# A change to a kernel

A Trainium2 kernel in raw Bass. Each change is traced through the code before it is run; then its result is given, and at the end why.

## The inputs

The reference program's inputs, by name, type and shape:

~~~text
L0_attn_x: float32 [16, 512, 256]
L0_attn_Wq: float32 [256, 256]
L0_attn_Wkv_short: float32 [256, 512]
L0_attn_Wkv_long: float32 [256, 512]
L0_attn_Wo: float32 [256, 256]
L0_attn_mix_weight: float32 []
L0_attn_decay_factor: float32 []
L0_ffn_wf: float32 [256, 256]
L0_ffn_uf: float32 [256, 256]
L0_ffn_bf: float32 [256]
L0_ffn_wi: float32 [256, 256]
L0_ffn_ui: float32 [256, 256]
L0_ffn_bi: float32 [256]
L0_ffn_wc: float32 [256, 256]
L0_ffn_uc: float32 [256, 256]
L0_ffn_bc: float32 [256]
L0_ffn_wo: float32 [256, 256]
L0_ffn_uo: float32 [256, 256]
L0_ffn_bo: float32 [256]
L0_ffn_in_c: float32 [256]
~~~

## The kernel

This version passes the check below. Parts that the changes do not touch are left out, as marked.

~~~python
import concourse.bass as bass
from concourse import mybir
from concourse.alu_op_type import AluOpType as ALU
from contextlib import ExitStack
F32 = mybir.dt.float32
F32R = mybir.dt.float32r
BF16 = mybir.dt.bfloat16
ACT = mybir.ActivationFunctionType
B, L, H = 16, 512, 256
P = 128
NH = 16
HD = H // NH
TC = L // P
KC = H // P
GH = 4
GATES = 3
UNITS = 2 * NH // GH
SLOTS = UNITS * TC
RING = 4
AHEAD = 8
SCALE = 0.25
PAIRS = 3
GAP = P // (GH * TC)
LEAD = 3
BACK = 4
EPS = 1e-5
BIAS_ROW = 3 * HD
NB = 2 * (TC - 1) + 1
MAX_ROW = BIAS_ROW + NB
ROWS = MAX_ROW + 2
HALF = P // 2
TINY = 2.0 ** -20
VW = HD + 1
VHALF = 8 * VW + HD - 1
KQ_ORDER = [1, 0, 2, 4, 3, 5]
TASKS = {0: ("ot", 0, -1), 2: ("v", (4,), 0), 3: ("v", (5,), 0), 4: ("v", (6,), 0), 6: ("ot", 1, -1), 7: ("v", (7,), 0),
# ... lines 37 to 39 left out
XT_SLOT, XT_LOAD_SLOT = 4, 10
EARLY, FIRST_SLOT = 3, 20
LATER_PIECES = ((3, 4), (5, 6), (7,))
NORM_SLOT = 25
COUNT = {"v": 8, "ot": 2, "wo": 4, "kq": 6}
def exists(b):
    return not isinstance(b, int) or 0 <= b < B
def wait(eng, sem, b, per, k):
    value = b * per + k
    if isinstance(value, int) and value <= 0:
        return
    eng.wait_ge(sem, value)
def bodies(body):
    for b in range(-1, B + 1):
        body(b)
def turned(b, m):
    sums = (b, m - 1) if m else (b - 1, UNITS - 1)
    maxima = unit_of(b, m + 1)
    return sums if exists(sums[0]) else None, maxima if exists(maxima[0]) else None
def has_task(b, s):
    if s not in TASKS or b == -1 and s < FIRST_SLOT:
        return False
    kind, n, off = TASKS[s]
    return any(turned(b, n)) if kind == "turn" else exists(b + off)
def pair_of(b, s, i):
    return (4 * (b * SLOTS + s) + i) % PAIRS
def unit_of(b, u):
    return (b, u) if u < UNITS else (b + 1, u - UNITS)
def attention_phase(nc, shared, x, xT, x1, Wq, Wks, Wkl, Wo, mix, decay, wx, uc, gate_bias, wo, uo, bo, in_c, ident, tri, eye, qrows, krows, kab):
    ctx = ExitStack()
    with ctx:
        sb = lambda n, s, d=F32: ctx.enter_context(nc.sbuf_tensor(n, s, d))
        pb = lambda n, s: ctx.enter_context(nc.psum_tensor(n, s, F32))
        sem = lambda n: ctx.enter_context(nc.semaphore(n))
        w_hi, w_lo = sb("w_hi", [P, 4, KC, H], F32R), sb("w_lo", [P, 4, KC, H], F32R)
        wv_hi, wv_lo = sb("wv_hi", [P, KC, 2, 2, P], F32R), sb("wv_lo", [P, KC, 2, 2, P], F32R)
        probs, id_sb, x1_stored = shared.probs, shared.ident, shared.x1_stored
        xt_in = shared.x_step[:, :, :].rearrange("p c n -> p (c n)").rearrange("p (k n) -> p k n", k=KC)
        x_res = sb("x_res", [P, TC, H])
        xt_h, xt_l = ([sb(f"xt_{n}{i}", [P, KC, L], F32R) for i in range(2)] for n in "hl")
# ... lines 80 to 90 left out
        res = sb("res", [P, TC, H])
# ... lines 92 to 97 left out
        MIX, DECAY, EXPM, DENOM, LONG, SHORT, C, ABS, FAR, NEAR, LAM, INV, SIGN, R = (small[:, i:i + 1] for i in range(14))
        TMP = small[:, 14:15]
        kab_sb = sb("kab_sb", [ROWS - BIAS_ROW, 4])
        NR = ROWS - BIAS_ROW
# ... lines 102 to 111 left out
        work = pb("work", [P, L])
# ... lines 113 to 116 left out
        rows_set, setup, ones_set, exp_mix = map(sem, ("rows_set", "setup", "ones_set", "exp_mix"))
# ... lines 118 to 125 left out
        rden_done, osum_done, bn_done, mv_done = map(sem, ("rden_done", "osum_done", "bn_done", "mv_done"))
        ln_step, normed = map(sem, ("ln_step", "normed"))
        done = {n: sem(f"{n}_done") for n in (*COUNT, "pvt", "shift")}
        w_hi_done, w_lo_done, rows_made, scales = map(sem, ("w_hi_done", "w_lo_done", "rows_made", "scales"))
        N_ROWS, N_SCALES, N_SETUP = 4, 13, 2
# ... lines 131 to 136 left out
        def load_rows(eng, dst, part, half, pos, order, loaded):
            for h in range(GH):
                at = pos + HD * h
                for r, src in enumerate(order):
                    to = HALF * (h % 2) + HD * r
                    eng.dma_start(dst[to:to + HD, h // 2, :].bitcast(F32), src[at:at + HD, part, half, :].bitcast(F32)).then_inc(loaded, 16)
# ... lines 143 to 161 left out
            def projected(b, n):
                if isinstance(b, int):
                    wait(sp, done["kq"], b, 6, KQ_ORDER.index(n) + 1)
            def load_k(b, u):
                if exists(b):
                    g, att = u // 2, u % 2
                    projected(b, 3 * (g // 2) + 2 * att)
                    wait(sp, b_full, b, 2 * SLOTS, 8 * (u - RING + 1))
                    load_rows(sp, k_op[u % RING], 2 * att, g // 2, 64 * (g % 2), (kq_h, kq_l, kq_h), k_loaded[u % RING])
            def load_q(b, g):
                if exists(b):
                    projected(b, 3 * (g // 2) + 1)
                    wait(sp, b_full, b, 2 * SLOTS, 2 * (8 * g - 14))
                    load_rows(sp, q_op[g], 1, g // 2, 64 * (g % 2), (kq_h, kq_h, kq_l), q_loaded[g])
# ... lines 176 to 207 left out
        def _(pool):
            for n, value in ((0, EPS), (1, -0.5), (2, -1.0)):
                pool.memset(consts[:, n, :], value).then_inc(ln_step, 1)
            pool.wait_ge(ln_step, 3)
            pool.memset(nmr[:, :], 0.0).then_inc(x1_stored, 16)
            def body(b):
                def add_attentions(bb, n):
                    wait(pool, done["pvt"], bb, UNITS, UNITS // 2 * (n + 1))
                    o = [a[:, :, NH // 2 * n:NH // 2 * (n + 1), :].rearrange("p t h d -> p t (h d)") for a in o_att]
                    pool.tensor_tensor(o_sum[:, :, P * n:P * n + P], o[0], o[1], ALU.add).then_inc(osum_done, 1)
                bb = b - 1
                if exists(bb):
                    add_attentions(bb, 1)
                if b >= 0 and exists(b + 1):
                    wait(pool, xt_hi, b + 1, 1, 1)
                    pool.tensor_tensor(xt_l[(b + 1) % 2][:, :, :], xt_in, xt_h[(b + 1) % 2][:, :, :].bitcast(F32),
                                       ALU.subtract).then_inc(xt_lo, 1)
                if exists(b):
                    add_attentions(b, 0)
                if exists(bb):
                    wait(pool, mv_done, bb, TC, TC)
                    pool.tensor_tensor(veps[:, :], mv[:, :, 1], consts[:, 0, :], ALU.add).then_inc(ln_step, 1)
                    wait(pool, ln_step, bb, 4, 3 + 1)
                    pool.tensor_tensor(rstd[:, :], veps[:, :], consts[:, 1, :], ALU.pow).then_inc(ln_step, 1)
                    pool.tensor_tensor(nmr[:, :], mv[:, :, 0], consts[:, 2, :], ALU.mult).then_inc(ln_step, 1)
                    wait(pool, ln_step, bb, 4, 3 + 3)
                    pool.tensor_tensor(nmr[:, :], nmr[:, :], rstd[:, :], ALU.mult).then_inc(ln_step, 1)
            bodies(body)
# ... lines 236 to 242 left out
            def weight_hi(n):
                hi, _, value, factor = weights[n]
                if n == 2:
                    act.wait_ge(scales, N_SCALES)
                act.wait_ge(weights_in[min(n, 3)], 16 if n < 3 else 3 * 16)
                act.activation(hi, value, ACT.Copy, scale=factor).then_inc(w_hi_done, 1)
# ... lines 249 to 261 left out
            def exp_pair(b, s, hp):
                wait(act, b_full, b, 2 * SLOTS, 2 * s + hp + 1)
                wait(act, pv_full, b, SLOTS, s - 1)
                act.activation(probs[:, s % 2, 2 * hp:2 * hp + 2, :], pairs_ps[pair_of(b, s, 2 * hp)][:, :, :], ACT.Exp,
                               scale=LAM if s // 4 % 2 else 1.0).then_inc(exp_done, 1)
# ... lines 267 to 318 left out
        def _(dve):
            made = {rows_made: 0, scales: 0}
            def step(count, *instructions):
                for i in instructions:
                    i.then_inc(count, 1)
                made[count] += len(instructions)
                dve.wait_ge(count, made[count])
# ... lines 326 to 340 left out
            def rows_of_bias():
                step(rows_made, dve.tensor_scalar(rows_out[0:NR, L:2 * L], rows_in[0:NR, L:2 * L], kab_sb[:, 2:3], None, ALU.mult),
                     dve.tensor_copy(rows_out[0:NR, 0:L], rows_in[0:NR, 0:L]),
                     dve.tensor_copy(rows_h[0:NB, 0:L], rows_tmp[0:NB, 0:L]),
                     dve.memset(TMP, 0.0))
                assert made[rows_made] == N_ROWS
# ... lines 347 to 350 left out
            def weights_rest(pieces):
                for n in pieces:
                    hi, lo, value, factor = weights[n]
                    dve.wait_ge(w_hi_done, n + 1)
                    dve.scalar_tensor_tensor(lo, value, factor, hi.bitcast(F32), ALU.mult, ALU.subtract).then_inc(w_lo_done, 1)
            weights_rest((0,))
            dve.wait_ge(xt_hi, 1)
            dve.tensor_tensor(xt_l[0][:, :, :], xt_in, xt_h[0][:, :, :].bitcast(F32), ALU.subtract).then_inc(xt_lo, 1)
            weights_rest((1, 2))
            dve.wait_ge(rows_in_sem, 2 * 16)
            rows_of_bias()
            for i, n in enumerate(KQ_ORDER[:EARLY]):
                weights_rest(LATER_PIECES[i])
                dve.wait_ge(kq_hi, i + 1)
                dve.scalar_tensor_tensor(kq_l[:, n % 3, n // 3, :], early_bank(i), SCALE if n % 3 == 1 else 1.0,
                                         kq_h[:, n % 3, n // 3, :].bitcast(F32), ALU.mult, ALU.subtract).then_inc(done["kq"], 1)
            dve.wait_ge(others_in, 3 * 16)
            dve.tensor_scalar(tri_b[:, :, :, :], tri_sb[:, :, :, :], R, None, ALU.mult).then_inc(setup, 1)
            dve.tensor_copy(eye_b[:, :], eye_sb[:, :]).then_inc(setup, 1)
            def rest(dst, hi, sem_hi, kind, bb, n, scale):
                wait(dve, sem_hi, bb, COUNT[kind], n + 1)
                dve.scalar_tensor_tensor(dst, work[:, :], scale, hi.bitcast(F32), ALU.mult, ALU.subtract).then_inc(done[kind], 1)
            def turn(b, m):
                sums, maxima = turned(b, m)
                wait(dve, full["turn"], b, UNITS, m + 2)
                if maxima:
                    bb, u = maxima
                    wait(dve, shift_loaded[u % 2], bb, 16 * UNITS // 2, 16 * (u // 2))
                    dve.tensor_scalar(shift_rows[:, u % 2, :].rearrange("p (g e) -> p g e", e=GAP), turned_maxima, -1.0, None,
                                      ALU.mult).then_inc(done["shift"], 1)
                if sums:
                    bb, u = sums
# ... lines 383 to 388 left out
                    dve.tensor_tensor(o_att[att][:, :, GH * g:GH * g + GH, :], o[:, :, :, 0:HD],
                                      rden[:, att, :, :].unsqueeze(3).to_broadcast([P, TC, GH, HD]),
                                      ALU.mult).then_inc(done["pvt"], 1)
            def add_rows(bb, *chunks):
                first, past = chunks[0], chunks[-1] + 1
                wait(dve, full["wo"], bb, 4, past)
                wait(dve, res_loaded, bb, 16, 16)
                wait(dve, x1_stored, bb, 16, 16)
                at = H * (first % 2)
                dve.tensor_tensor(res[:, first:past, :], work[:, at:at + H * len(chunks)].rearrange("p (t n) -> p t n", n=H),
                                  x_res[:, first:past, :], ALU.add).then_inc(done["wo"], len(chunks))
                wait(dve, done["wo"], bb, 4, past)
                for t in chunks:
                    dve.bn_stats(stats[:, t, :], res[:, t, :]).then_inc(bn_done, 1)
            def body(b):
                for s in range(SLOTS):
                    if s == 22 and exists(b - 1):
                        wait(dve, bn_done, b - 1, TC, TC)
                    bb, u = unit_of(b, (s + AHEAD) // 4)
                    def reduce(hp, bb=bb, u=u, s=s):
                        if exists(bb):
                            wait(dve, a_full, bb, 8 * UNITS, 8 * u + 2 * (s % 4) + hp + 1)
                            dve.reduce_max(maxes[:, u % 2, :, hp, s % 4], pairs_ps[pair_of(b, s, 2 * hp + 1)][:, :, :],
                                           mybir.AxisListType.X).then_inc(a_reduced, 1)
# ... lines 413 to 426 left out
                    if s == 22 and exists(b - 1):
                        for t in range(TC):
                            dve.bn_aggr(mv[:, t, :], stats[:, t, :]).then_inc(mv_done, 1)
            bodies(body)
        @block.tensor
        def _(pe):
            def three(out, lhs, rhs, ks=range(KC)):
                last = None
                for k in ks:
                    for a, c in ((0, 0), (1, 0), (0, 1)):
                        last = pe.matmul(out, lhs(a, k), rhs(c, k), start=(k == 0 and a + c == 0), stop=(k == KC - 1 and c == 1))
                return last
            def diagonal(bank, which, h, chunk, last):
                at = HALF * (h % 2)
                for half in range(2):
                    yield pe.matmul(bank[:, P * chunk + HALF * half:P * chunk + HALF * half + HALF], tri_b[at:at + HALF, which, half, :],
                                    eye_b[at:at + HALF, :], start=False, stop=last and half == 1)
# ... lines 444 to 459 left out
            def scores_for_max(b, s, hp):
# ... lines 461 to 464 left out
                if c == 0 and hp == 0:
                    wait(pe, k_loaded[u % RING], bb, 384, 192 * (u // RING + 1))
                    wait(pe, q_loaded[u // 2], bb, 192, 192)
                    if isinstance(bb, int) and bb == 0 and u == 0:
                        pe.wait_ge(others_in, 3 * 16)
                        pe.wait_ge(done["kq"], EARLY)
                        pe.wait_ge(rows_set, 16 * 4 * RING)
                        pe.wait_ge(setup, N_SETUP)
                        pe.wait_ge(ones_set, 1)
                if exists(b):
                    wait(pe, exp_done, b, 2 * SLOTS, 2 * s + hp)
# ... lines 476 to 481 left out
                return last, banks
            def diagonals(banks, which, c):
                for pair in zip(*(diagonal(banks[:, j, :], which, j, c, True) for j in range(2))):
                    last = pair[1]
                return last
# ... lines 487 to 501 left out
            def weigh(b, s):
# ... lines 503 to 505 left out
                if c == 0:
                    wait(pe, pv_copied, b, UNITS, u)
                    if u in (0, UNITS // 2):
                        wait(pe, done["v"], b, 8, 4 if u == 0 else 8)
                for h in range(GH):
                    at = VW * (GH * (g % 2) + h)
# ... lines 512 to 514 left out
            def project(out, n, xt, ks):
                w, cols = (1, 0, 2)[n % 3], n // 3
                return three(out, lambda a, k: (w_hi, w_lo)[a][:, w, k, P * cols:P * cols + P], lambda a, k: xt[a][:, k, :], ks)
            def work_free(b, s):
                for back in range(1, SLOTS + 1):
                    at, ob = (s - back, b) if s >= back else (s - back + SLOTS, b - 1)
                    if has_task(ob, at):
                        kind, n, off = TASKS[at]
                        if kind == "turn":
                            sums, maxima = turned(ob, n)
                            if sums:
                                wait(pe, done["pvt"], sums[0], UNITS, sums[1] + 1)
                            if maxima:
                                wait(pe, done["shift"], maxima[0], UNITS, maxima[1] + 1)
                        elif kind == "kq":
                            if n[1]:
                                wait(pe, done["kq"], ob + off, 6, KQ_ORDER.index(n[0]) + 1)
                        else:
                            wait(pe, done[kind], ob + off, COUNT[kind], (n if kind == "ot" else n[-1]) + 1)
                        break
            def work_task(b, s):
# ... lines 536 to 558 left out
                if kind == "wo":
                    wait(pe, done["ot"], bb, 2, 2)
                    for t in n:
                        at = H * (t % 2)
# ... lines 563 to 574 left out
            def body(b):
                for s in range(SLOTS):
                    scores(b, s, 0)
                    if has_task(b, s):
                        work_task(b, s)
                    scores(b, s, 1)
                    bb, ss = (b, s - 1) if s else (b - 1, SLOTS - 1)
                    if exists(bb):
                        weigh(bb, ss)
            pe.wait_ge(xt_lo, 1)
            for i, n in enumerate(KQ_ORDER[:EARLY]):
                pe.wait_ge(w_lo_done, (2, 1, 3)[n])
                project(early_bank(i), n, (xt_h[0], xt_l[0]), range(KC)).then_inc(full["kq"], 1)
            bodies(body)
class Shared:
    def __init__(self, nc, ctx):
        sb = lambda n, s: ctx.enter_context(nc.sbuf_tensor(n, s, F32))
        sem = lambda n: ctx.enter_context(nc.semaphore(n))
        self.ident = sb("ident_sb", [P, P])
        self.x_step = sb("x_step", [P, TC, H])
        self.bias_in, self.c_in, self.bo_row = sb("bias_in", [P, GATES, KC]), sb("c_in", [P, KC]), sb("bo_row", [P, H])
# ... lines 596 to 602 left out
def recurrence_phase(nc, shared, x1, out):
    T = B
    ctx = ExitStack()
    with ctx:
        sb = lambda n, s, d=F32: ctx.enter_context(nc.sbuf_tensor(n, s, d))
        pb = lambda n, s: ctx.enter_context(nc.psum_tensor(n, s, F32))
        sem = lambda n: ctx.enter_context(nc.semaphore(n))
        wx_h, wx_l = sb("wx_h", [P, GATES, KC, H], F32R), sb("wx_l", [P, GATES, KC, H], F32R)
        uc_h, uc_l = sb("uc_h", [P, GATES, KC, H], F32R), sb("uc_l", [P, GATES, KC, H], F32R)
        wo_h, wo_l = sb("wo_h", [P, 2, KC, H], F32R), sb("wo_l", [P, 2, KC, H], F32R)
        hpre = sb("hpre", [P, T, TC, H])
        x_step, id_sb, x_in, bias_in = shared.x_step, shared.ident, shared.x_in, shared.bias_in
        xt_h, xt_l = sb("xs_h", [P, KC, L], F32R), sb("xs_l", [P, KC, L], F32R)
        act_out = sb("act_out", [P, KC, GATES, L])
        state, keep, gain = sb("state", [P, KC, L]), sb("keep", [P, KC, L]), sb("gain", [P, KC, L])
        s_h, s_l = sb("s_h", [P, KC, L], F32R), sb("s_l", [P, KC, L], F32R)
        bias, c_out = sb("bias", [P, GATES, KC]), sb("c_out", [P, TC, H])
        x_back, summed = sb("x_back", [P, BACK, TC, H]), sb("summed", [P, BACK, TC, H])
        stats, mv = sb("stats2", [P, BACK, TC, 6]), sb("mv2", [P, BACK, TC, 2])
        veps, rstd, nmr = (sb(n, [P, BACK, TC]) for n in ("veps2", "rstd2", "nmr2"))
        consts, fence = sb("consts2", [P, 3, TC]), sb("fence", [P, 1])
        gate_ps = [pb(f"gate_ps{i}", [P, L]) for i in range(GATES * KC)]
        work = [pb(f"work2_{i}", [P, L]) for i in range(2)]
        w_hi, w_lo, biased, state_set, state_hi_set, xs_full, xs_hi, xs_lo = map(sem, (
            "w2_hi_done", "w2_lo_done", "biased", "state_set", "state_hi_set", "xs_full", "xs_hi", "xs_lo"))
        hp_full, hp_done, gate_full, gate_done, kept, gained, s_done, s_hi, s_lo = map(sem, (
            "hp_full", "hp_done", "gate_full", "gate_done", "kept", "gained", "s_done", "s_hi_done", "s_lo_done"))
        co_full, co_done, pool_added, dve_added, tanh_done, sum_done, bn_done, mv_done, ln_step, normed = map(sem, (
            "co_full", "co_done", "pool_added", "dve_added", "tanh_done", "sum_done", "bn2_done", "mv2_done", "ln2_step", "normed2"))
        in_back = [sem(f"in_back{i}") for i in range(BACK)]
        stored = [sem(f"stored{i}") for i in range(BACK)]
        pieces = ((shared.output_in, 2, wo_h[:, 0, :, :], wo_l[:, 0, :, :], shared.stage_o[:, 0, :, :], 1.0),
# ... lines 635 to 639 left out
        def rounds(eng, round_of_steps):
            round_of_steps(0, True, False)
            with eng.Fori(1, T // BACK - 1) as r:
                round_of_steps(r, False, False)
            round_of_steps(T // BACK - 1, False, True)
        @block.sync
        def _(sp):
            sp.wait_ge(shared.x1_stored, 16 + 16 * B)
            for t in range(BACK):
                sp.dma_start(x_back[:, t, :, :], tokens(x1[t])).then_inc(in_back[t], 16)
            for t in range(T):
                if t + BACK < T:
                    sp.wait_ge(sum_done, t + 1)
                    sp.dma_start(x_back[:, t % BACK, :, :], tokens(x1[t + BACK])).then_inc(in_back[t % BACK], 16)
                sp.wait_ge(normed, TC * (t + 1))
                sp.dma_start(tokens(out[t]), summed[:, t % BACK, :, :]).then_inc(stored[t % BACK], 16)
            for i in range(BACK):
                sp.wait_ge(stored[i], 16 * T // BACK)
        @block.gpsimd
        def _(pool):
            for n, value in ((0, EPS), (1, -0.5), (2, -1.0)):
                pool.memset(consts[:, n, :], value).then_inc(ln_step, 1)
            pool.wait_ge(ln_step, 3)
            pool.wait_ge(co_done, 2)
            pool.wait_ge(hp_done, 2 * T)
            def add_state(t):
                pool.tensor_tensor(hpre[:, t, 1:TC, :], hpre[:, t, 1:TC, :], c_out[:, 1:TC, :], ALU.add).then_inc(pool_added, 1)
            def scales(r, i, first):
                t = r * BACK + i
                if not first:
                    pool.wait_ge(normed, t * TC - (BACK - 1) * TC)
                pool.wait_ge(mv_done, t * TC + TC)
                pool.tensor_tensor(veps[:, i, :], mv[:, i, :, 1], consts[:, 0, :], ALU.add).then_inc(ln_step, 1)
                pool.wait_ge(ln_step, t * 4 + 3 + 1)
                pool.tensor_tensor(rstd[:, i, :], veps[:, i, :], consts[:, 1, :], ALU.pow).then_inc(ln_step, 1)
                pool.tensor_tensor(nmr[:, i, :], mv[:, i, :, 0], consts[:, 2, :], ALU.mult).then_inc(ln_step, 1)
                pool.wait_ge(ln_step, t * 4 + 3 + 3)
                pool.tensor_tensor(nmr[:, i, :], nmr[:, i, :], rstd[:, i, :], ALU.mult).then_inc(ln_step, 1)
            def round_of_steps(r, first, last):
                for i in range(BACK):
                    if i + LEAD < BACK or not last:
                        add_state(r * BACK + i + LEAD)
                    scales(r, i, first)
            for t in range(LEAD):
                add_state(t)
            rounds(pool, round_of_steps)
        @block.scalar
        def _(act):
            def weight_hi(n):
                loaded, loads, hi, _, value, factor = pieces[n]
                act.wait_ge(loaded, 16 * loads)
                act.activation(hi, value, ACT.Copy, scale=factor).then_inc(w_hi, 1)
            def gate(t, n):
                k, g = n // GATES, n % GATES
                act.wait_ge(gate_full, t * 6 + n + 1)
                act.activation(act_out[:, k, g, :], gate_ps[n][:, :], ACT.Tanh, bias=bias[:, g, k:k + 1],
                               scale=0.5 if g < 2 else 1.0).then_inc(gate_done, 1)
            def state_hi(t, k):
                act.wait_ge(s_done, t * 2 + k + 1)
                act.activation(s_h[:, k, :], state[:, k, :], ACT.Copy).then_inc(s_hi, 1)
            def step_hi(t, k):
                act.wait_ge(xs_full, t * 2 + k + 1)
                act.activation(xt_h[:, k, :], work[k][:, :], ACT.Copy).then_inc(xs_hi, 1)
            def keep_hpre(t):
                act.wait_ge(hp_full, t * 2 + 1)
                act.activation(hpre[:, t, 0:2, :], work[0][:, :].rearrange("p (c n) -> p c n", c=2), ACT.Copy).then_inc(hp_done, 1)
            def load_step(t):
                act.dma_start(x_step[:, :, :], tokens(x1[t])).then_inc(x_in, 16)
            act.wait_ge(shared.x1_stored, 16 + 16 * B)
            step_hi(0, 0)
            step_hi(0, 1)
# ... lines 711 to 718 left out
            load_step(2)
            act.wait_ge(biased, 2)
            def step(t, more, further, load):
                for n in range(5):
                    gate(t, n)
                state_hi(t, 0)
                gate(t, 5)
                state_hi(t, 1)
                if more:
                    keep_hpre(t + 1)
                if further:
                    step_hi(t + 2, 0)
                    step_hi(t + 2, 1)
                if load:
                    load_step(t + 3)
            with act.Fori(0, T - 3) as t:
                step(t, True, True, True)
            step(T - 3, True, True, False)
            step(T - 2, True, False, False)
            step(T - 1, False, False, False)
            def tanh_out(t):
                act.wait_ge(pool_added, t + 1)
                act.wait_ge(dve_added, t + 1)
                act.activation(hpre[:, t, :, :], hpre[:, t, :, :], ACT.Tanh).then_inc(tanh_done, 1)
            def normalise(r, i):
                t = r * BACK + i
                act.wait_ge(ln_step, t * 4 + 3 + 4)
                for c in range(TC):
                    act.activation(summed[:, i, c, :], summed[:, i, c, :], ACT.Identity, bias=nmr[:, i, c:c + 1],
                                   scale=rstd[:, i, c:c + 1]).then_inc(normed, 1)
            def round_of_steps(r, first, last):
                for i in range(BACK):
                    if i + LEAD < BACK or not last:
                        tanh_out(r * BACK + i + LEAD)
                    normalise(r, i)
            for t in range(LEAD):
                tanh_out(t)
            rounds(act, round_of_steps)
        @block.vector
        def _(dve):
            def weight_lo(n):
                _, _, hi, lo, value, factor = pieces[n]
                dve.wait_ge(w_hi, n + 1)
                dve.scalar_tensor_tensor(lo, value, factor, hi.bitcast(F32), ALU.mult, ALU.subtract).then_inc(w_lo, 1)
            def step_lo(t, k):
                dve.wait_ge(xs_hi, t * 2 + k + 1)
                dve.tensor_tensor(xt_l[:, k, :], work[k][:, :], xt_h[:, k, :].bitcast(F32), ALU.subtract).then_inc(xs_lo, 1)
            def keep_hpre(t):
                dve.wait_ge(hp_full, t * 2 + 2)
                dve.tensor_copy(hpre[:, t, 2:4, :], work[1][:, :].rearrange("p (c n) -> p c n", c=2)).then_inc(hp_done, 1)
            def keep_state(t, k):
                dve.wait_ge(gate_done, t * 6 + 3 * k + 1)
                dve.scalar_tensor_tensor(keep[:, k, :], act_out[:, k, 0, :], 1.0, state[:, k, :], ALU.add, ALU.mult).then_inc(kept, 1)
            def add_gain(t, k):
                dve.wait_ge(gate_done, t * 6 + 3 * k + 3)
                dve.scalar_tensor_tensor(gain[:, k, :], act_out[:, k, 1, :], 1.0, act_out[:, k, 2, :], ALU.add, ALU.mult).then_inc(gained, 1)
                dve.wait_ge(kept, t * 2 + k + 1)
                dve.wait_ge(gained, t * 2 + k + 1)
                dve.scalar_tensor_tensor(state[:, k, :], keep[:, k, :], 0.5, gain[:, k, :], ALU.mult, ALU.add).then_inc(s_done, 1)
            def state_lo(t, k):
                dve.wait_ge(s_hi, t * 2 + k + 1)
                dve.tensor_tensor(s_l[:, k, :], state[:, k, :], s_h[:, k, :].bitcast(F32), ALU.subtract).then_inc(s_lo, 1)
            dve.wait_ge(shared.x1_stored, 16 + 16 * B)
            dve.wait_ge(shared.params_in, 3 * 16)
            dve.memset(gain[:, 0, :], 2.0).then_inc(state_set, 1)
            dve.tensor_scalar(bias[:, 0:2, :], bias_in[:, 0:2, :], 0.5, None, ALU.mult).then_inc(biased, 1)
            dve.tensor_copy(bias[:, 2, :], bias_in[:, 2, :]).then_inc(biased, 1)
            step_lo(0, 0)
            step_lo(0, 1)
            weight_lo(0)
            weight_lo(1)
            keep_hpre(0)
            dve.wait_ge(state_set, 1)
            for k in range(KC):
                dve.tensor_scalar(state[:, k, :], gain[:, 0, :], shared.c_in[:, k:k + 1], None, ALU.mult).then_inc(state_set, 1)
            dve.wait_ge(state_set, 1 + KC)
            dve.tensor_copy(s_h[:, :, :], state[:, :, :]).then_inc(state_hi_set, 1)
            dve.wait_ge(state_hi_set, 1)
            for k in range(KC):
                dve.tensor_tensor(s_l[:, k, :], state[:, k, :], s_h[:, k, :].bitcast(F32), ALU.subtract).then_inc(s_lo, 1)
            weight_lo(2)
            weight_lo(3)
            step_lo(1, 0)
            step_lo(1, 1)
            def step(t, more, further):
                keep_state(t, 0)
                add_gain(t, 0)
                keep_state(t, 1)
                state_lo(t, 0)
                add_gain(t, 1)
                state_lo(t, 1)
                if more:
                    keep_hpre(t + 1)
                if further:
                    step_lo(t + 2, 0)
                    step_lo(t + 2, 1)
            with dve.Fori(0, T - 2) as t:
                step(t, True, True)
            step(T - 2, True, False)
            step(T - 1, False, False)
            for i in range(2):
                dve.wait_ge(co_full, i + 1)
                dve.tensor_tensor(c_out[:, 2 * i:2 * i + 2, :], work[i][:, :].rearrange("p (c n) -> p c n", c=2),
                                  shared.bo_row[:, :].unsqueeze(1).to_broadcast([P, 2, H]), ALU.add).then_inc(co_done, 1)
            dve.wait_ge(co_done, 2)
            dve.wait_ge(hp_done, 2 * T)
            def add_state(t):
                dve.tensor_tensor(hpre[:, t, 0, :], hpre[:, t, 0, :], c_out[:, 0, :], ALU.add).then_inc(dve_added, 1)
            def add_x(r, i, first):
                t = r * BACK + i
                dve.wait_ge(tanh_done, t + 1)
                dve.wait_ge(in_back[i], r * 16 + 16)
                if not first:
                    dve.wait_ge(stored[i], r * 16)
                dve.tensor_tensor(summed[:, i, :, :], x_back[:, i, :, :], hpre[:, t, :, :], ALU.add).then_inc(sum_done, 1)
            def round_of_steps(r, first, last):
                for i in range(BACK):
                    t = r * BACK + i
                    dve.wait_ge(sum_done, t + 1)
                    for c in range(TC):
                        dve.bn_stats(stats[:, i, c, :], summed[:, i, c, :]).then_inc(bn_done, 1)
                    if i + 1 < BACK:
                        add_x(r, i + 1, first)
                    elif not last:
                        add_x(r + 1, 0, False)
                    if i + LEAD < BACK or not last:
                        add_state(t + LEAD)
                    if not first:
                        dve.wait_ge(ln_step, t * 4 - (BACK - 1) * 4 + 3)
                    dve.wait_ge(bn_done, t * TC + TC)
                    dve.memset(fence[:, :], 0.0)
                    for c in range(TC):
                        dve.bn_aggr(mv[:, i, c, :], stats[:, i, c, :]).then_inc(mv_done, 1)
            for t in range(LEAD):
                add_state(t)
            add_x(0, 0, True)
            rounds(dve, round_of_steps)
        @block.tensor
        def _(pe):
            parts = [(0, 0), (1, 0), (0, 1)]
            def transpose_step(t, first):
                pe.wait_ge(x_in, t * 16 + 16)
                for k in range(KC):
                    if not first:
                        pe.wait_ge(hp_done, t * 2)
                    for c in range(TC):
                        last = pe.transpose(work[k][:, P * c:P * c + P], x_step[:, c, P * k:P * k + P], id_sb[:, :])
                    last.then_inc(xs_full, 1)
            def tokens_by(i, lhs, w, done):
                for j in range(2):
                    c = 2 * i + j
                    terms = [(k, a, d) for k in range(KC) for a, d in parts]
                    for m, (k, a, d) in enumerate(terms):
                        last = pe.matmul(work[i][:, H * j:H * j + H], lhs[a][:, k, P * c:P * c + P], (wo_h, wo_l)[d][:, w, k, :],
                                         start=(m == 0), stop=(m == len(terms) - 1))
                last.then_inc(done, 1)
            def gates_of(n, k, lhs, rhs, start, stop):
                g, mc = n % GATES, n // GATES
                for m, (a, d) in enumerate(parts):
                    last = pe.matmul(gate_ps[n][:, :], lhs[a][:, g, k, P * mc:P * mc + P], rhs[d][:, k, :],
                                     start=start and m == 0, stop=stop and m == len(parts) - 1)
                return last
            def from_x(t, first):
                pe.wait_ge(xs_lo, t * 2 + 2)
                if first:
                    pe.wait_ge(w_lo, 1)
                for i in range(2):
                    tokens_by(i, (xt_h, xt_l), 0, hp_full)
                if first:
                    pe.wait_ge(w_lo, 2)
                for n in range(GATES * KC):
                    if not first:
                        pe.wait_ge(gate_done, t * 6 - 5 + n)
                    for k in range(KC):
                        gates_of(n, k, (wx_h, wx_l), (xt_h, xt_l), k == 0, False)
            def from_state(t):
                for k in range(KC):
                    pe.wait_ge(s_lo, t * 2 + k + 1)
                    for n in range(GATES * KC):
                        last = gates_of(n, k, (uc_h, uc_l), (s_h, s_l), False, k == KC - 1)
                        if k == KC - 1:
                            last.then_inc(gate_full, 1)
            transpose_step(0, True)
            from_x(0, True)
            transpose_step(1, False)
            pe.wait_ge(w_lo, 3)
            with pe.Fori(0, T - 2) as t:
                from_state(t)
                from_x(t + 1, False)
                transpose_step(t + 2, False)
            from_state(T - 2)
            from_x(T - 1, False)
            from_state(T - 1)
            pe.wait_ge(s_lo, 2 * T + 2)
            pe.wait_ge(hp_done, 2 * T)
            pe.wait_ge(w_lo, 4)
            for i in range(2):
                tokens_by(i, (s_h, s_l), 1, co_full)
def build(nc, x, xT, Wq, Wkv_short, Wkv_long, Wo, mix, decay, wx, uc, gate_bias, wo, uo, bo, in_c,
          ident, tri, eye, qrows, krows, kab, out):
    x1 = nc.dram_tensor("x1_dram", [B, L, H], F32, kind="Internal").ap()
    with ExitStack() as ctx:
        shared = Shared(nc, ctx)
        attention_phase(nc, shared, x, xT, x1, Wq, Wkv_short, Wkv_long, Wo, mix, decay, wx, uc, gate_bias, wo, uo, bo, in_c,
                        ident, tri, eye, qrows, krows, kab)
        recurrence_phase(nc, shared, x1, out)
# ... lines 925 to 932 left out
        before, own = (chunk < n).astype(np.float32), (chunk == n).astype(np.float32)
# ... lines 934 to 943 left out
def kernel(**inputs):
# ... lines 945 to 959 left out
    args = [nc.dram_tensor(k, v.shape, mybir.dt.from_np(v.dtype), kind="ExternalInput").ap() for k, v in arrays.items()]
    out = nc.dram_tensor("out", (B, L, H), F32, kind="ExternalOutput").ap()
# ... lines 962 to 965 left out
~~~

## The check

Each version is built for the chip and then run in the instruction-level simulator with its race detector on. The run must end, and the outputs must be finite and agree with the reference within bounds. A version can fail by a data race, a semaphore race, a deadlock, NaN or inf, wrong values, a read of memory that it has not written, or a refusal by the build. The simulator fills memory that was never written with NaN and refuses most reads of bytes that still belong to an earlier tile.

## Change 1, to the kernel above

~~~diff
--- before.py
+++ after.py
@@ -616,19 +616,24 @@
         act_out = sb("act_out", [P, KC, GATES, L])
         state, keep, gain = sb("state", [P, KC, L]), sb("keep", [P, KC, L]), sb("gain", [P, KC, L])
         s_h, s_l = sb("s_h", [P, KC, L], F32R), sb("s_l", [P, KC, L], F32R)
-        bias, c_out = sb("bias", [P, GATES, KC]), sb("c_out", [P, TC, H])
+        bias, id_r, ones = sb("bias", [P, GATES, KC]), sb("id_r", [P, P], F32R), sb("ones", [1, P])
+        co_h, co_l = sb("co_h", [P, TC, H], F32R), sb("co_l", [P, TC, H], F32R)
         x_back, summed = sb("x_back", [P, BACK, TC, H]), sb("summed", [P, BACK, TC, H])
         stats, mv = sb("stats2", [P, BACK, TC, 6]), sb("mv2", [P, BACK, TC, 2])
         veps, rstd, nmr = (sb(n, [P, BACK, TC]) for n in ("veps2", "rstd2", "nmr2"))
         consts, fence = sb("consts2", [P, 3, TC]), sb("fence", [P, 1])
-        gate_ps = [pb(f"gate_ps{i}", [P, L]) for i in range(GATES * KC)]
-        work = [pb(f"work2_{i}", [P, L]) for i in range(2)]
+        banks = pb("banks", [P, GATES * KC + 2, L])
+        gate_ps = [banks[:, i, :] for i in range(GATES * KC)]
+        work = [banks[:, GATES * KC + i, :] for i in range(2)]
+        share = [banks[:, i, 0:H] for i in (6, 7, 0, 1)]
+        pair_at = [2, 4, 6, 0]
+        out_ps = [banks[:, i:i + 2, :] for i in pair_at]
         w_hi, w_lo, biased, state_set, state_hi_set, xs_full, xs_hi, xs_lo = map(sem, (
             "w2_hi_done", "w2_lo_done", "biased", "state_set", "state_hi_set", "xs_full", "xs_hi", "xs_lo"))
         hp_full, hp_done, gate_full, gate_done, kept, gained, s_done, s_hi, s_lo = map(sem, (
             "hp_full", "hp_done", "gate_full", "gate_done", "kept", "gained", "s_done", "s_hi_done", "s_lo_done"))
-        co_full, co_done, pool_added, dve_added, tanh_done, sum_done, bn_done, mv_done, ln_step, normed = map(sem, (
-            "co_full", "co_done", "pool_added", "dve_added", "tanh_done", "sum_done", "bn2_done", "mv2_done", "ln2_step", "normed2"))
+        ones_set, co_full, co_hi, co_lo, out_full, tanh_done, sum_done, bn_done, mv_done, ln_step, normed = map(sem, (
+            "ones2_set", "co_full", "co_hi", "co_lo", "out_full", "tanh_done", "sum_done", "bn2_done", "mv2_done", "ln2_step", "normed2"))
         in_back = [sem(f"in_back{i}") for i in range(BACK)]
         stored = [sem(f"stored{i}") for i in range(BACK)]
         pieces = ((shared.output_in, 2, wo_h[:, 0, :, :], wo_l[:, 0, :, :], shared.stage_o[:, 0, :, :], 1.0),
@@ -660,10 +665,6 @@
             for n, value in ((0, EPS), (1, -0.5), (2, -1.0)):
                 pool.memset(consts[:, n, :], value).then_inc(ln_step, 1)
             pool.wait_ge(ln_step, 3)
-            pool.wait_ge(co_done, 2)
-            pool.wait_ge(hp_done, 2 * T)
-            def add_state(t):
-                pool.tensor_tensor(hpre[:, t, 1:TC, :], hpre[:, t, 1:TC, :], c_out[:, 1:TC, :], ALU.add).then_inc(pool_added, 1)
             def scales(r, i, first):
                 t = r * BACK + i
                 if not first:
@@ -677,11 +678,7 @@
                 pool.tensor_tensor(nmr[:, i, :], nmr[:, i, :], rstd[:, i, :], ALU.mult).then_inc(ln_step, 1)
             def round_of_steps(r, first, last):
                 for i in range(BACK):
-                    if i + LEAD < BACK or not last:
-                        add_state(r * BACK + i + LEAD)
                     scales(r, i, first)
-            for t in range(LEAD):
-                add_state(t)
             rounds(pool, round_of_steps)
         @block.scalar
         def _(act):
@@ -692,17 +689,17 @@
             def gate(t, n):
                 k, g = n // GATES, n % GATES
                 act.wait_ge(gate_full, t * 6 + n + 1)
-                act.activation(act_out[:, k, g, :], gate_ps[n][:, :], ACT.Tanh, bias=bias[:, g, k:k + 1],
+                act.activation(act_out[:, k, g, :], gate_ps[n], ACT.Tanh, bias=bias[:, g, k:k + 1],
                                scale=0.5 if g < 2 else 1.0).then_inc(gate_done, 1)
             def state_hi(t, k):
                 act.wait_ge(s_done, t * 2 + k + 1)
                 act.activation(s_h[:, k, :], state[:, k, :], ACT.Copy).then_inc(s_hi, 1)
             def step_hi(t, k):
                 act.wait_ge(xs_full, t * 2 + k + 1)
-                act.activation(xt_h[:, k, :], work[k][:, :], ACT.Copy).then_inc(xs_hi, 1)
+                act.activation(xt_h[:, k, :], work[k], ACT.Copy).then_inc(xs_hi, 1)
             def keep_hpre(t):
                 act.wait_ge(hp_full, t * 2 + 1)
-                act.activation(hpre[:, t, 0:2, :], work[0][:, :].rearrange("p (c n) -> p c n", c=2), ACT.Copy).then_inc(hp_done, 1)
+                act.activation(hpre[:, t, 0:2, :], work[0].rearrange("p (c n) -> p c n", c=2), ACT.Copy).then_inc(hp_done, 1)
             def load_step(t):
                 act.dma_start(x_step[:, :, :], tokens(x1[t])).then_inc(x_in, 16)
             act.wait_ge(shared.x1_stored, 16 + 16 * B)
@@ -736,10 +733,13 @@
             step(T - 3, True, True, False)
             step(T - 2, True, False, False)
             step(T - 1, False, False, False)
-            def tanh_out(t):
-                act.wait_ge(pool_added, t + 1)
-                act.wait_ge(dve_added, t + 1)
-                act.activation(hpre[:, t, :, :], hpre[:, t, :, :], ACT.Tanh).then_inc(tanh_done, 1)
+            for c in range(TC):
+                act.wait_ge(co_full, c + 1)
+                act.activation(co_h[:, c, :], share[c], ACT.Copy).then_inc(co_hi, 1)
+            def tanh_out(t, i):
+                act.wait_ge(out_full, t + 1)
+                act.activation(hpre[:, t, :, :].rearrange("p c n -> p (c n)").rearrange("p (i n) -> p i n", i=2), out_ps[i],
+                               ACT.Tanh).then_inc(tanh_done, 1)
             def normalise(r, i):
                 t = r * BACK + i
                 act.wait_ge(ln_step, t * 4 + 3 + 4)
@@ -749,10 +749,10 @@
             def round_of_steps(r, first, last):
                 for i in range(BACK):
                     if i + LEAD < BACK or not last:
-                        tanh_out(r * BACK + i + LEAD)
+                        tanh_out(r * BACK + i + LEAD, (i + LEAD) % BACK)
                     normalise(r, i)
             for t in range(LEAD):
-                tanh_out(t)
+                tanh_out(t, t)
             rounds(act, round_of_steps)
         @block.vector
         def _(dve):
@@ -762,10 +762,10 @@
                 dve.scalar_tensor_tensor(lo, value, factor, hi.bitcast(F32), ALU.mult, ALU.subtract).then_inc(w_lo, 1)
             def step_lo(t, k):
                 dve.wait_ge(xs_hi, t * 2 + k + 1)
-                dve.tensor_tensor(xt_l[:, k, :], work[k][:, :], xt_h[:, k, :].bitcast(F32), ALU.subtract).then_inc(xs_lo, 1)
+                dve.tensor_tensor(xt_l[:, k, :], work[k], xt_h[:, k, :].bitcast(F32), ALU.subtract).then_inc(xs_lo, 1)
             def keep_hpre(t):
                 dve.wait_ge(hp_full, t * 2 + 2)
-                dve.tensor_copy(hpre[:, t, 2:4, :], work[1][:, :].rearrange("p (c n) -> p c n", c=2)).then_inc(hp_done, 1)
+                dve.tensor_copy(hpre[:, t, 2:4, :], work[1].rearrange("p (c n) -> p c n", c=2)).then_inc(hp_done, 1)
             def keep_state(t, k):
                 dve.wait_ge(gate_done, t * 6 + 3 * k + 1)
                 dve.scalar_tensor_tensor(keep[:, k, :], act_out[:, k, 0, :], 1.0, state[:, k, :], ALU.add, ALU.mult).then_inc(kept, 1)
@@ -780,9 +780,11 @@
                 dve.tensor_tensor(s_l[:, k, :], state[:, k, :], s_h[:, k, :].bitcast(F32), ALU.subtract).then_inc(s_lo, 1)
             dve.wait_ge(shared.x1_stored, 16 + 16 * B)
             dve.wait_ge(shared.params_in, 3 * 16)
+            dve.memset(ones[:, :], 1.0).then_inc(ones_set, 1)
             dve.memset(gain[:, 0, :], 2.0).then_inc(state_set, 1)
             dve.tensor_scalar(bias[:, 0:2, :], bias_in[:, 0:2, :], 0.5, None, ALU.mult).then_inc(biased, 1)
             dve.tensor_copy(bias[:, 2, :], bias_in[:, 2, :]).then_inc(biased, 1)
+            dve.tensor_copy(id_r[:, :], id_sb[:, :]).then_inc(biased, 1)
             step_lo(0, 0)
             step_lo(0, 1)
             weight_lo(0)
@@ -816,14 +818,9 @@
                 step(t, True, True)
             step(T - 2, True, False)
             step(T - 1, False, False)
-            for i in range(2):
-                dve.wait_ge(co_full, i + 1)
-                dve.tensor_tensor(c_out[:, 2 * i:2 * i + 2, :], work[i][:, :].rearrange("p (c n) -> p c n", c=2),
-                                  shared.bo_row[:, :].unsqueeze(1).to_broadcast([P, 2, H]), ALU.add).then_inc(co_done, 1)
-            dve.wait_ge(co_done, 2)
-            dve.wait_ge(hp_done, 2 * T)
-            def add_state(t):
-                dve.tensor_tensor(hpre[:, t, 0, :], hpre[:, t, 0, :], c_out[:, 0, :], ALU.add).then_inc(dve_added, 1)
+            for c in range(TC):
+                dve.wait_ge(co_hi, c + 1)
+                dve.tensor_tensor(co_l[:, c, :], share[c], co_h[:, c, :].bitcast(F32), ALU.subtract).then_inc(co_lo, 1)
             def add_x(r, i, first):
                 t = r * BACK + i
                 dve.wait_ge(tanh_done, t + 1)
@@ -841,16 +838,12 @@
                         add_x(r, i + 1, first)
                     elif not last:
                         add_x(r + 1, 0, False)
-                    if i + LEAD < BACK or not last:
-                        add_state(t + LEAD)
                     if not first:
                         dve.wait_ge(ln_step, t * 4 - (BACK - 1) * 4 + 3)
                     dve.wait_ge(bn_done, t * TC + TC)
                     dve.memset(fence[:, :], 0.0)
                     for c in range(TC):
                         dve.bn_aggr(mv[:, i, c, :], stats[:, i, c, :]).then_inc(mv_done, 1)
-            for t in range(LEAD):
-                add_state(t)
             add_x(0, 0, True)
             rounds(dve, round_of_steps)
         @block.tensor
@@ -864,18 +857,18 @@
                     for c in range(TC):
                         last = pe.transpose(work[k][:, P * c:P * c + P], x_step[:, c, P * k:P * k + P], id_sb[:, :])
                     last.then_inc(xs_full, 1)
-            def tokens_by(i, lhs, w, done):
+            def hidden(i):
                 for j in range(2):
                     c = 2 * i + j
                     terms = [(k, a, d) for k in range(KC) for a, d in parts]
                     for m, (k, a, d) in enumerate(terms):
-                        last = pe.matmul(work[i][:, H * j:H * j + H], lhs[a][:, k, P * c:P * c + P], (wo_h, wo_l)[d][:, w, k, :],
+                        last = pe.matmul(work[i][:, H * j:H * j + H], (xt_h, xt_l)[a][:, k, P * c:P * c + P], (wo_h, wo_l)[d][:, 0, k, :],
                                          start=(m == 0), stop=(m == len(terms) - 1))
-                last.then_inc(done, 1)
+                last.then_inc(hp_full, 1)
             def gates_of(n, k, lhs, rhs, start, stop):
                 g, mc = n % GATES, n // GATES
                 for m, (a, d) in enumerate(parts):
-                    last = pe.matmul(gate_ps[n][:, :], lhs[a][:, g, k, P * mc:P * mc + P], rhs[d][:, k, :],
+                    last = pe.matmul(gate_ps[n], lhs[a][:, g, k, P * mc:P * mc + P], rhs[d][:, k, :],
                                      start=start and m == 0, stop=stop and m == len(parts) - 1)
                 return last
             def from_x(t, first):
@@ -883,7 +876,7 @@
                 if first:
                     pe.wait_ge(w_lo, 1)
                 for i in range(2):
-                    tokens_by(i, (xt_h, xt_l), 0, hp_full)
+                    hidden(i)
                 if first:
                     pe.wait_ge(w_lo, 2)
                 for n in range(GATES * KC):
@@ -909,11 +902,46 @@
             from_state(T - 2)
             from_x(T - 1, False)
             from_state(T - 1)
-            pe.wait_ge(s_lo, 2 * T + 2)
-            pe.wait_ge(hp_done, 2 * T)
+            def keep_in_banks(t):
+                for i in range(2):
+                    pe.matmul(out_ps[t % BACK][:, i, :], id_sb[:, :], hpre[:, t, 2 * i:2 * i + 2, :].rearrange("p c n -> p (c n)"),
+                              start=True, stop=False)
+            def add_share(t):
+                for i in range(2):
+                    for part in (co_h, co_l):
+                        last = pe.matmul(out_ps[t % BACK][:, i, :], id_r[:, :], part[:, 2 * i:2 * i + 2, :].rearrange("p c n -> p (c n)"),
+                                         start=False, stop=part is co_l)
+                last.then_inc(out_full, 1)
+            def share_of_state(k):
+                pe.wait_ge(s_lo, 2 * T + k + 1)
+                for c in range(TC):
+                    for a, d in parts:
+                        last = pe.matmul(share[c], (s_h, s_l)[a][:, k, P * c:P * c + P], (wo_h, wo_l)[d][:, 1, k, :],
+                                         start=False, stop=(k == KC - 1 and d == 1))
+                    if k == KC - 1:
+                        last.then_inc(co_full, 1)
+            pe.wait_ge(ones_set, 1)
             pe.wait_ge(w_lo, 4)
-            for i in range(2):
-                tokens_by(i, (s_h, s_l), 1, co_full)
+            for c in range(TC):
+                if c == 0:
+                    pe.wait_ge(hp_done, 2 * T)
+                if c == 2:
+                    pe.wait_ge(gate_done, 6 * T - 4)
+                pe.matmul(share[c], ones[:, :], shared.bo_row[0:1, :], start=True, stop=False)
+            share_of_state(0)
+            pe.wait_ge(gate_done, 6 * T - 2)
+            keep_in_banks(0)
+            share_of_state(1)
+            pe.wait_ge(gate_done, 6 * T)
+            keep_in_banks(1)
+            pe.wait_ge(co_lo, TC)
+            add_share(0)
+            add_share(1)
+            for t in range(2, T):
+                if t >= BACK:
+                    pe.wait_ge(tanh_done, t - BACK + 1)
+                keep_in_banks(t)
+                add_share(t)
 def build(nc, x, xT, Wq, Wkv_short, Wkv_long, Wo, mix, decay, wx, uc, gate_bias, wo, uo, bo, in_c,
           ident, tri, eye, qrows, krows, kab, out):
     x1 = nc.dram_tensor("x1_dram", [B, L, H], F32, kind="Internal").ap()
~~~

### Trace

1. The diff, hunk by hunk.
- Allocation: `c_out` goes; `id_r`, `ones`, `co_h` and `co_l` arrive. Eight PSUM tensors become one, `banks`, with views `gate_ps` (0 to 5), `work` (6, 7), `share` (6, 7, 0, 1, columns 0:256) and `out_ps` (pairs 2-3, 4-5, 6-7, 0-1). Semaphores `co_done`, `pool_added`, `dve_added` go; `ones_set`, `co_hi`, `co_lo`, `out_full` come.
- Pool: loses `add_state` and its waits on `co_done` and `hp_done`.
- ACT: AP spellings change; it gains the `co_h` copies, and `tanh_out(t, i)` reads PSUM.
- DVE: gains the `ones` memset and the `id_r` copy (a third `biased` increment). It loses the `c_out` add and `add_state`, and gains `co_l`.
- PE: `tokens_by` becomes `hidden`; new tail `share_of_state`, `keep_in_banks`, `add_share`.

2. Space. PSUM: 8 × 512 × 4 = 16384 bytes, the whole partition, as with the former 6 + 2 tensors. SBUF growth is 8192 + 512 + 512 − 4096 = 5120 bytes. Printed recurrence tensors: weights 32768, `hpre` 65536, `xt` 8192, `act_out` 12288, state/keep/gain 12288, `s` 8192, `co` 8192, `x_back` and `summed` 32768, `id_r` and `ones` 1024, small ones about 780: about 182028. Printed shared ones add 5664; `probs` at 2 × 4 × 512 fp32, as indexed, adds 16384; a separate `stage_o` would add 4096. That gives about 208172 against about 208 KiB. The rest of `Shared` is left out, so the total is not complete; nothing printed exceeds the limit.

3. Operand legality. `banks[:, i, :]` is a 2-D AP that is sliced again, the form `diagonal` already takes with `banks[:, j, :]`. Each matmul output is at most 512 fp32 in one bank. `ones[:, :]` is [1, 128] and `shared.bo_row[0:1, :]` is [1, 256]: K = 1, both fp32, partition 0. `id_sb` with `hpre` is fp32 with fp32; `id_r` with `co_h`/`co_l` is F32R with F32R, each written as F32R by a compute engine. `tanh_out` reads [128, 2, 512] over two banks, the shape `exp_pair` also reads. Its output merges the contiguous c and n of `hpre[:, t]`, and a dynamic t changes only the offset. Pool touches no PSUM.

4. Who writes the new operands? `ones` is set after DVE passes `params_in`, and PE does `pe.wait_ge(ones_set, 1)`, which also orders the `bo_row` load before PE's read. `id_r` increments `biased` to 3, but nobody waits for 3. Is PE's read of it unordered? PE reads it first in `add_share(0)`, after `pe.wait_ge(co_lo, TC)`. Those four increments come from later DVE instructions. The Trainium skill gives VectorE a strict FIFO queue, and its DRAIN section says the next op does not start until the pipe empties. Its warning about a missing wait concerns a following DVE op reading fresh bytes; here the reader is PE, after a much later DVE completion. DVE also passes waits on its own later increments, such as `state_set` at 3. Ordered.
`act.wait_ge(biased, 2)`: increments 1 and 2 are the two bias writes, ahead of the `id_r` copy on the same queue, so value 2 still means both were written.

5. Seeding `share`. For c = 0, 1 (banks 6, 7) PE waits `hp_done` 2T = 32, so both engines have read `work` for all 16 steps; `step_hi` and `step_lo` finished before the last `hidden`. For c = 2, 3 (banks 0, 1), `gate_done` ≥ 6·16 − 4 = 92 = 6·15 + 2: gates 0 and 1 of step 15 are read. `start=True` clears each bank's bits; the four groups lie in four different banks, so none clears another's.

6. `share_of_state`. `s_lo` gains 2 at the start and 2 per step. Step 15 with k = 0 makes 33 = 2T + 1, and k = 1 makes 34. Both waits name those values, so `s_h` (through `s_hi`) and `s_l` are final. `w_lo` ≥ 4 covers `wo` part 1. Stop is set at k = 1, d = 1, which is the last of `parts`; `co_full` rises once for each c.

7. `keep_in_banks(0)` runs between the two k halves and writes banks 2, 3 after `gate_done` ≥ 94, that is gates 0 to 3. Open groups are in 6, 7, 0, 1, so they are untouched. `keep_in_banks(1)` writes 4, 5 after 96. Could this deadlock? ACT runs gates 0 to 4, `state_hi(15, 0)`, then gate 5. Those need `gate_full` and `s_done`, already independent of PE's tail. No cycle.

8. `co_h` and `co_l`. ACT reads `share[c]` after `co_full` c + 1; DVE reads the same bank only after `co_hi` c + 1. PE does not write those banks until t = 2 (6, 7) and t = 3 (0, 1), past `co_lo` ≥ 4. That wait implies ACT's reads too, through `co_hi`. No bank has two engines at once.

9. Steady tail. t = 0, 1, 2, 3 use pairs 2-3, 4-5, 6-7, 0-1. At t = 4 PE waits `tanh_done` ≥ 1, and pair 2-3 has been read. Middle t = 9: `tanh_done` ≥ 6, so t = 5 (same slot 1) is read. Last t = 15: ≥ 12, t = 11, slot 3. ACT passes slot `(i + LEAD) % BACK`; for r = 0, i = 0 it is t = 3, slot 3; for r = 2, i = 1 it is t = 12, slot 0; the last is r = 3, i = 0, t = 15, slot 3. These agree with `t % BACK`. `out_full` rises once per t, and the wait is t + 1.
Progress: tanh(4) in round 0 needs `out_full` 5, which needs `tanh_done` 1, set before the rounds. `normalise(0)` needs Pool, then DVE, then `tanh_done` 2, also set before the rounds. No cycle.

10. `hpre` in place. Tanh overwrites `hpre[t]` while PE reads it through `keep_in_banks(t)`; `out_full` comes from the last matmul of `add_share(t)`, and PE completes matmuls in order. DVE's `add_x` waits `tanh_done` t + 1, so its removed `hp_done` wait is not missed.

11. Pool's removed waits guarded only `hpre` and `c_out`. `scales` still waits `mv_done` and `ln_step`. One doubt: `consts2` moves by 5 KiB and Pool fills it early. What lay there during attention depends on omitted allocation lines and on the block's end, so no conflict is shown. The other moved tensors that are first written by DVE, ACT or SP follow their `x1_stored` waits.

12. Values. Each out pair gets `hpre` (start), then `co_h` and `co_l` added over identical columns; chunks 2i and 2i + 1 match in both. `co_h + co_l` holds the final state's share plus bias, with the bias entered once, by K = 1. Tanh then takes the same sum as before, up to rounding.

13. Weighing. No fault follows from the printed lines. The riskiest new access is the reuse of banks 6, 7, 0, 1 by `out_ps` after `share`; `pe.wait_ge(co_lo, TC)` closes it. Next is PE's read of `id_r`, closed by the same wait. The residual doubts are the moved addresses and the omitted allocations. The version is expected to pass.

Verdict before the run: it passes the check (chance of passing: 83 in 100).

### Result

The version passed the check.

## Why change 1 passed

A near version read memory that it had not written, or went out of bounds:

~~~text
RuntimeError: Attempt to read data for sbuf tensor res (id: 41) accessed memory that's potentially conflicting with
  - ones (line 607, 
~~~

From that version to this one:

~~~diff
--- before.py
+++ after.py
@@ -665,5 +665,4 @@
             for n, value in ((0, EPS), (1, -0.5), (2, -1.0)):
                 pool.memset(consts[:, n, :], value).then_inc(ln_step, 1)
-            pool.memset(ones[:, :], 1.0).then_inc(ones_set, 1)
             pool.wait_ge(ln_step, 3)
             def scales(r, i, first):
@@ -782,4 +781,5 @@
             dve.wait_ge(shared.x1_stored, 16 + 16 * B)
             dve.wait_ge(shared.params_in, 3 * 16)
+            dve.memset(ones[:, :], 1.0).then_inc(ones_set, 1)
             dve.memset(gain[:, 0, :], 2.0).then_inc(state_set, 1)
             dve.tensor_scalar(bias[:, 0:2, :], bias_in[:, 0:2, :], 0.5, None, ALU.mult).then_inc(biased, 1)
~~~

The easiest place to break is the first write of `ones`. The recurrence's SBUF tensors reuse addresses of attention tensors, and in the near version the message names the pair: a read of `res` met bytes belonging to `ones`. There Pool ran `pool.memset(ones[:, :], 1.0)` right after its `consts` memsets, with no wait on `x1_stored`. Pool's last attention work is the `nmr` product for the last batch. ACT's normalisation of `res` and the stores to `x1` presumably follow it, on lines partly left out. Which instruction made the read is not named; likely one of the stores.

In this version DVE writes `ones` after `dve.wait_ge(shared.x1_stored, 16 + 16 * B)`, a value of 272: 16 from Pool's `nmr` memset and 16 for each of 16 stores. By then the last store out of `res` has landed, so nobody reads `res` again. PE reads `ones` only after `pe.wait_ge(ones_set, 1)`.

The deciding rule, from the message and the code, is that a tensor laid over another phase's tensor may be written only after the last access to the bytes they share. Later, `pe.wait_ge(co_lo, TC)` keeps `keep_in_banks(2)` and `keep_in_banks(3)` off the `share` banks until ACT and DVE have read them.

The trace in hindsight. The forecast was right. The deciding remark is in step 11: moved tensors first written by DVE "follow their `x1_stored` waits". Step 4 credited `params_in` for `ones` and did not ask whose bytes lay there, and step 13 ranked bank reuse first, so the overlap with `res` was closed only in passing. Recounted and agreeing: 5120 bytes of growth, the 208172 sum, waits 92, 94, 96, 33, 34 and the tanh slots. Step 2's total and step 11's doubt on `consts` rested on left-out allocations; the pass settles both for this layout, the doubt on `consts` in the simulator only. Step 4's drain argument omits the page's remark that an instruction that is not held starts earlier; chip order for `id_r` is not run.

To carry over. When a change adds a tensor to a later phase that reuses an earlier phase's SBUF, find the engine that writes it first and check that this engine is ordered after the earlier phase's last access to those bytes, here through `x1_stored`.
